# Output-bias addition to the residual tiles moved from GpSimd arithmetic to one accumulating DMA per chunk, with its semaphore counts

A Trainium2 kernel in raw Bass, reviewed for correctness before it was run.

## The reference

~~~python
import numpy as np
import jax
import jax.numpy as jnp
def _softmax(x, axis=-1):
    return jax.nn.softmax(x, axis=axis)
def _gelu(x):
    return jax.nn.gelu(x, approximate=True)
def _silu(x):
    return jax.nn.silu(x)
def _sigmoid(x):
    return jax.nn.sigmoid(x)
def _layernorm(x, axis=-1, eps=1e-05):
    m = jnp.mean(x, axis=axis, keepdims=True)
    v = jnp.var(x, axis=axis, keepdims=True)
    return (x - m) / jnp.sqrt(v + eps)
def _scatter_add(tgt, idx, src, axis=0):
    return tgt.at[idx].add(src)
def _segment_sum(src, seg, n):
    return jax.ops.segment_sum(src, seg, n)
kernel_name = 'mk_xattn_ffn_d1_seqx_r2_444e0b'
def setup_inputs(seed: int=0):
    np.random.seed(seed)
    _w = jnp.asarray
    def _rec_inputs():
        import jax
        import jax.numpy as jnp
        _rk = jax.random.key(seed)
        x = -0.0003929 + 0.9999 * jax.random.normal(jax.random.fold_in(_rk, 1), (4, 2048, 512), jnp.float32)
        _lenS = 2048 - jax.random.randint(jax.random.fold_in(_rk, 7), (4,), 0, max(1, 2048 // 4) + 1, jnp.int32)
        _lenS2 = 77 - jax.random.randint(jax.random.fold_in(_rk, 8), (4,), 0, max(1, 77 // 4) + 1, jnp.int32)
        _ctx_512P = jax.random.normal(jax.random.fold_in(_rk, 11), (4, 16, 256), jnp.float32)
        _ctx_512c = jax.random.dirichlet(jax.random.fold_in(_rk, 511), 0.3 * jnp.ones((16,), jnp.float32), (4, 77))
        _ctx_512t = jnp.einsum('bsk,bkd->bsd', _ctx_512c, _ctx_512P)
        _ctx_512t = _ctx_512t * jax.lax.rsqrt(jnp.mean(jnp.square(_ctx_512t)) + 1e-12) * 0.953939
        ctx_512 = -1.39393e-06 + 0.999914 * (_ctx_512t + 0.3 * jax.random.normal(jax.random.fold_in(_rk, 611), (4, 77, 256), jnp.float32))
        return (x, ctx_512)
    x, ctx_512 = _rec_inputs()
    def _L0_xattn_setup():
        import jax, jax.numpy as jnp
        import numpy as np
        HEADS = 16
        D_MODEL = 512
        IMG_MODEL = 256
        D_K = D_MODEL // HEADS
        key = jax.random.key(seed)
        ks = jax.random.split(key, 12)
        B, LQ, LKV = (8, 1024, 512)
        s_dm = 1.0 / np.sqrt(D_MODEL)
        s_im = 1.0 / np.sqrt(IMG_MODEL)
        return {'q': jax.random.normal(ks[0], (B, LQ, D_MODEL), jnp.float32), 'k': jax.random.normal(ks[1], (B, LKV, IMG_MODEL), jnp.float32), 'v': jax.random.normal(ks[2], (B, LKV, IMG_MODEL), jnp.float32), 'Wq': jax.random.normal(ks[3], (D_MODEL, D_MODEL), jnp.float32) * s_dm, 'bq': jnp.zeros((D_MODEL,), jnp.float32), 'Wk': jax.random.normal(ks[4], (IMG_MODEL, D_MODEL), jnp.float32) * s_im, 'bk': jnp.zeros((D_MODEL,), jnp.float32), 'Wv': jax.random.normal(ks[5], (IMG_MODEL, D_MODEL), jnp.float32) * s_im, 'bv': jnp.zeros((D_MODEL,), jnp.float32), 'Wo': jax.random.normal(ks[6], (D_MODEL, D_MODEL), jnp.float32) * s_dm, 'bo': jnp.zeros((D_MODEL,), jnp.float32)}
    _L0_xattn_all = _L0_xattn_setup()
    _L0_xattn_in = {k: v for k, v in _L0_xattn_all.items() if k in ('Wq', 'bq', 'Wk', 'bk', 'Wv', 'bv', 'Wo', 'bo')}
    del _L0_xattn_all
    def _L0_ffn_setup():
        import jax, jax.numpy as jnp
        import numpy as np
        B, S, H, E = (2, 4096, 512, 8)
        SCALE = 0.5
        key = jax.random.key(seed)
        k1, k2 = jax.random.split(key)
        x = jax.random.normal(k1, (B, S, H), dtype=jnp.float32)
        gate_w = jax.random.normal(k2, (E, H), dtype=jnp.float32) * 0.02
        coeff = SCALE * (1.0 + 0.05 * jnp.arange(E, dtype=jnp.float32))
        expert_w = coeff[:, None, None] * jnp.eye(H, dtype=jnp.float32)
        return {'x': x, 'gate_w': gate_w, 'expert_w': expert_w}
    _L0_ffn_all = _L0_ffn_setup()
    _L0_ffn_in = {k: v for k, v in _L0_ffn_all.items() if k in ('gate_w', 'expert_w')}
    del _L0_ffn_all
    return {'x': x, 'ctx_512': ctx_512, 'L0_xattn_Wq': _L0_xattn_in['Wq'], 'L0_xattn_bq': _L0_xattn_in['bq'], 'L0_xattn_Wk': _L0_xattn_in['Wk'], 'L0_xattn_bk': _L0_xattn_in['bk'], 'L0_xattn_Wv': _L0_xattn_in['Wv'], 'L0_xattn_bv': _L0_xattn_in['bv'], 'L0_xattn_Wo': _L0_xattn_in['Wo'], 'L0_xattn_bo': _L0_xattn_in['bo'], 'L0_ffn_gate_w': _L0_ffn_in['gate_w'], 'L0_ffn_expert_w': _L0_ffn_in['expert_w']}
def reference(x, ctx_512, L0_xattn_Wq, L0_xattn_bq, L0_xattn_Wk, L0_xattn_bk, L0_xattn_Wv, L0_xattn_bv, L0_xattn_Wo, L0_xattn_bo, L0_ffn_gate_w, L0_ffn_expert_w):
    import jax
    import jax.numpy as jnp
    def _L0_xattn_ref(q, k, v, Wq, bq, Wk, bk, Wv, bv, Wo, bo):
        import jax, jax.numpy as jnp
        import numpy as np
        HEADS = 16
        D_MODEL = 512
        IMG_MODEL = 256
        D_K = D_MODEL // HEADS
        B, LQ, _ = q.shape
        LKV = k.shape[1]
        qh = (q @ Wq + bq).reshape(B, LQ, HEADS, D_K).transpose(0, 2, 1, 3)
        kh = (k @ Wk + bk).reshape(B, LKV, HEADS, D_K).transpose(0, 2, 1, 3)
        vh = (v @ Wv + bv).reshape(B, LKV, HEADS, D_K).transpose(0, 2, 1, 3)
        scale = 1.0 / np.sqrt(D_K)
        scores = jnp.einsum('bhqd,bhkd->bhqk', qh, kh) * scale
        attn = jax.nn.softmax(scores, axis=-1)
        out = jnp.einsum('bhqk,bhkd->bhqd', attn, vh)
        concat = out.transpose(0, 2, 1, 3).reshape(B, LQ, D_MODEL)
        return concat @ Wo + bo
    def _L0_ffn_ref(x, gate_w, expert_w):
        import jax, jax.numpy as jnp
        import numpy as np
        B, S, H, E = (2, 4096, 512, 8)
        SCALE = 0.5
        scores = jnp.einsum('bsh,eh->bse', x, gate_w)
        chosen = jnp.argmax(scores, axis=-1)
        onehot = jax.nn.one_hot(chosen, gate_w.shape[0], dtype=x.dtype)
        expert_out = jnp.einsum('bsh,efh->bsef', x, expert_w)
        return x + jnp.einsum('bsef,bse->bsf', expert_out, onehot)
    x = x + _L0_xattn_ref(_layernorm(x, axis=-1), ctx_512, ctx_512, L0_xattn_Wq, L0_xattn_bq, L0_xattn_Wk, L0_xattn_bk, L0_xattn_Wv, L0_xattn_bv, L0_xattn_Wo, L0_xattn_bo)
    x = x + _L0_ffn_ref(_layernorm(x, axis=-1), L0_ffn_gate_w, L0_ffn_expert_w)
    return x
_drawn_inputs = setup_inputs
def setup_inputs(seed=0):
    import zlib
    import numpy as np
    out = dict(_drawn_inputs(seed))
    spreads = {'L0_xattn_bq': (0.0, 0.389),
     'L0_xattn_bk': (0.0, 0.8),
     'L0_xattn_bv': (0.0, 0.1),
     'L0_xattn_bo': (0.0, 0.1)}
    factors = {'L0_ffn_gate_w': 2.778}
    for name, (base, spread) in spreads.items():
        noise = np.random.default_rng([zlib.crc32(name.encode()), seed]).standard_normal(out[name].shape)
        drawn = base * np.exp(spread * noise) if base else spread * noise
        out[name] = jnp.asarray(drawn.astype(out[name].dtype))
    for name, factor in factors.items():
        out[name] = (out[name] * factor).astype(out[name].dtype)
    return out
~~~

## The kernel before

This version passed the check below.

Parts that the change does not touch are left out, as marked.

~~~python
import math
from contextlib import ExitStack
import concourse.bass as bass
from concourse import mybir
F32, F32R, F16, BF16, I32 = (mybir.dt.float32, mybir.dt.float32r, mybir.dt.float16,
                             mybir.dt.bfloat16, mybir.dt.int32)
ALU = mybir.AluOpType
ACT = mybir.ActivationFunctionType
X = mybir.AxisListType.X
P = 128
B, LQ, DM = 4, 2048, 512
LK, DC = 77, 256
H = 16
DK = DM // H
E = 8
EPS = 1e-5
KT = DM // P
CT = DC // P
HG = P // DK
TPC = 4
CH = TPC * P
NCHUNK = B * LQ // CH
CPB = NCHUNK // B
P_DVE = 2
KR = 3 * DK + 1
VR = 96
VC = DK + 1
NTOK = B * LQ
REGION = NTOK + P
ROW = DM + 3
C_RSTD, C_NMR, C_ID = DM, DM + 1, DM + 2
NTILE = NTOK // P + E
UNROLL = 8
SCALE = 1.0 / float(DK) ** 0.5
TOP = 16384.0
def order(text):
    names = [(w.rstrip("0123456789"), w) for w in text.split()]
    return [(kind, *(int(d) for d in w[len(kind):])) for kind, w in names]
STEPS = order("""
    T0 T1 NM C0 T2 C1 T3 O0 C2 S00 S01 Q0 S02 S03 O1 S10 M00 C3 S11 M01 Q1 S12 PV0 S13 M02 GC M03 M10 S20 S21 M11 M12
    O2 M13 S22 S23 Q2 R S30 S31 PV1 M20 Q3 S32 M21 S33 M22 PV2 M23 O3 M30 GX PV3 M31 M32 M33
""")
VECTOR = order("""
    T0 T1 NM C0 T2 C1 K T3 O0 B0 P00 P01 C2 Q0 O1 M00 B1 L0 C3 M01 L1 P10 P11 L2 Q1 M02 GC M03 L3 M10 M11 H P20 LE P21
    M12 V0 O2 M13 B2 Q2 R V1 M20 SL P30 Q3 M21 M22 M23 V2 P31 O3 M30 B3 GX VE M31 M32 M33 V3
""")
SCALAR = order("""
    T0 T1 C0 T2 C1 T3 S00 S01 C2 Q0 S02 S03 C3 S10 S11 Q1 S12 S13 S20 S21 S22 S23 Q2 X0 S30 S31 Q3 S32 X1 X2 S33 X3
""")
GPSIMD = order("""
    A0 A1 A2 P02 P03 A3 P12 P13 F P22 P23 P32 P33 G D
""")
STEPS_LAST = order("""
    NM C0 C1 C2 C3 O0 S00 S01 O1 S02 S03 O2 S10 S11 GC O3 S12 S13 E00 E01 S20 S21 R PV0 E02 E03 S22 S23 E10 E11
    PV1 S30 S31 E12 E13 S32 S33 E20 E21 PV2 E22 E23 PV3
""")
VECTOR_LAST = order("""
    NM C0 C1 C2 C3 O0 B0 P00 P01 O1 B1 O2 B2 P10 GC H O3 B3 VE P11 E00 E01 P20 R SL V0 E02 E03 P21 E10 E11 V1 P30 E12
    E13 P31 E20 E21 V2 E22 E23 V3
""")
SCALAR_LAST = order("""
    C0 C1 C2 C3 S00 S01 S02 S03 S10 S11 S12 S13 E00 E01 S20 S21 E02 E03 S22 S23 E10 E11 S30 S31 E12 E13 S32 S33
    E20 E21 E22 E23
""")
STEPS_END = order("""
    C0 C1 C2 C3 E30 O0 E31 GC E32 O1 R E33 O2 E40 E41 O3 E42 E43 E50 E51 E52 E53 E60 E61 E62 E63 E70 E71 E72 E73
""")
VECTOR_END = order("""
    C0 C1 C2 C3 E30 O0 B0 E31 GC H E32 O1 B1 R PD SL E33 TA O2 B2 E40 E41 O3 B3 VE TB E42 E43 E50 E51 E52 E53
    E60 E61 E62 E63 E70 E71 E72 E73
""")
SCALAR_END = order("""
    C0 C1 C2 C3 E30 E31 E32 E33 E40 E41 E42 E43 E50 E51 E52 E53 E60 E61 E62 E63 E70 E71 E72 E73
""")
FRONT, CORE, TAIL = {"T", "Q", "M", "GX"}, {"NM", "S", "PV", "P", "V", "K", "A"}, {"C", "O", "GC", "R", "B", "H", "VE", "SL", "G", "D"}
NEXT = {"X", "L", "LE", "F"}
BANKED = {"T", "C", "NM", "Q", "M", "O", "GX", "GC", "R", "E"}
SPLIT = {"T", "C", "Q", "E"}
WB, SB = 4, 2
def steps_of(front, core, tail, new=False, table=STEPS):
    return [s for s in table if (s[0] in FRONT and front) or (s[0] in CORE and core) or (s[0] in TAIL and tail)
            or (s[0] in NEXT and new)]
assert VECTOR.index(("GC",)) < VECTOR.index(("GX",))
assert STEPS[-1] == ("M", KT - 1, TPC - 1)
for _pe, _dve, _act in ((STEPS, VECTOR, SCALAR), (STEPS_LAST, VECTOR_LAST, SCALAR_LAST), (STEPS_END, VECTOR_END, SCALAR_END)):
    for _kinds, _table in ((BANKED, _dve), (SPLIT, _act)):
        assert [s for s in _pe if s[0] in _kinds] == [s for s in _table if s[0] in _kinds]
ENDINGS = {id(STEPS): (STEPS_LAST, STEPS_END), id(VECTOR): (VECTOR_LAST, VECTOR_END),
           id(SCALAR): (SCALAR_LAST, SCALAR_END)}
class Chunk:
    def __init__(self, b, c):
        self.b, self.c = b, c
    def plus(self, k):
# ... lines 94 to 100 left out
    @property
    def slot(self):
        return self.c % CPB
    @property
    def batch(self):
        return self.b + self.c // CPB
    def is_(self, k):
        return self.static and self.n == k
    def steps(self, table=STEPS):
        i = self.n if self.static else 1
        if i >= NCHUNK - 1 and id(table) in ENDINGS:
            return ENDINGS[id(table)][i - NCHUNK + 1]
        return steps_of(i < NCHUNK - 1, 0 <= i < NCHUNK, i >= 1, i < NCHUNK - 2, table)
    def number(self, what, kinds):
# ... lines 115 to 117 left out
        k = own.index(what)
        if self.is_(-1):
            return k
        if self.is_(0):
            return first + k
        if self.is_(NCHUNK):
            before = len([s for s in STEPS_LAST if s[0] in kinds])
            return first + second + full * (NCHUNK - 2) + before + k
        return (self.n - 1) * full + (first + second + k)
def build(nc, x, ctx, Wq, bq, Wk, bk, Wv, bv, Wo, bo, gate_w, expert_w, out):
    es = ExitStack()
    sems = {}
    def sb(name, shape, dt=F32, stack=es):
        return stack.enter_context(nc.sbuf_tensor(name, shape, dt))
    def sem(name):
        if name not in sems:
            sems[name] = es.enter_context(nc.semaphore(name))
# ... lines 135 to 145 left out
    rows = nc.dram_tensor("rows_by_expert", [E * REGION + 2 * P, ROW], F32)
    rows = rows.ap()
    k_st = nc.dram_tensor("key_stacks", [3 * DK, H, B + 1, LK], F32).ap()
# ... lines 149 to 153 left out
    S_WQ, S_WO, S_G, S_V, S_WG, S_E = range(6)
# ... lines 155 to 162 left out
    ve2 = sb("ve2", [P, TPC])
    slot = sb("slot", [P, 2, TPC], I32)
    attention = ExitStack()
    def sa(name, shape, dt=F32):
# ... lines 167 to 176 left out
    ones = sa("ones", [P, P], BF16)
    bo_rep = sa("bo_rep", [P, DM])
    bq_s = sa("bq_s", [P, KT])
    gate_c = sa("gate_c", [P, E])
# ... lines 181 to 203 left out
    SLOT = 2 * KT * DM * 2
    def at(name, shape, dt, where, more=0):
        return nc.alloc_sbuf_tensor_at(name, shape, dt, offset=low + place[where] + more)
    def slot_at(name, shape, dt, k, more=0):
        return at(name, shape, dt, "experts", k * SLOT + more)
    xt = [slot_at(f"xt_{c}", [P, TPC, DM], F32, k) for c, k in ((0, 1), (1, 2), (2, 0))]
    xt.append(at("xt_3", [P, TPC, DM], F32, "xt3"))
    xn = slot_at("xn", [P, TPC, DM], F32, 3)
    xnT = [slot_at(f"xnT_{s}", [P, KT, CH], F16, 4, n * SLOT // 2) for n, s in enumerate(("hi", "lo"))]
# ... lines 213 to 217 left out
    def row_factors(m, pool, do):
        par = m.slot % 2
        wait_alone(pool, "ln2_stats", m.n + 1)
        do(nc.gpsimd.tensor_tensor(pay[:, par, :, C_RSTD], ve2[:], pows[:, 0, :], ALU.pow))
# ... lines 222 to 248 left out
    with ExitStack() as st:
# ... lines 250 to 257 left out
        BQ, BK, BO, BV = range(4)
# ... lines 259 to 269 left out
        M_CX, M_WV = 6, 7
        onesf = sp_("onesf", [P, P])
        NB = 8
        bank = [st.enter_context(nc.psum_tensor(f"prep{i}", [P, 512], F32)) for i in range(NB)]
# ... lines 274 to 415 left out
        def _(act):
# ... lines 417 to 459 left out
            for t in range(TPC):
                nc.scalar.activation(xn[:, t, :], xt[0][:, t, :], ACT.Identity, scale=rstd[:, t:t + 1],
                                     bias=nmr[:, t:t + 1]).then_inc(sem("xn_ready"), 1)
        @blk.vector
        def _(dve):
            do = steps(dve, "dve_prep")
            XY = mybir.AxisListType.XY
# ... lines 467 to 527 left out
            def chunk_0():
# ... lines 529 to 534 left out
                do(last)
                nc.vector.tensor_scalar(ve[:], mv[:, :, 1], EPS, None, ALU.add).then_inc(sem("ln_stats"), 1)
            jobs = {("cx", 0): after_cx, ("g",): before_k, ("k", KT - 1): before_v, vs[0]: wq_max, vs[1]: gate_split,
                    ("wgT",): chunk_0, ("bo",): wo_lo, vs[3]: wq_lo}
            for u in by_dve:
# ... lines 540 to 548 left out
                elif kind == "k":
                    g, = at
                    last = nc.vector.scalar_tensor_tensor(
                        out=k_nat[1][:, g, :, :], in0=ps[:, 0:B * LK].rearrange("p (b s) -> p b s", b=B),
                        scalar=bvec[:, BK, g:g + 1], in1=k_nat[0][:, g, :, :].bitcast(F32), op0=ALU.add,
                        op1=ALU.subtract)
                elif kind == "v":
# ... lines 556 to 563 left out
                elif kind == "bo":
                    dve.wait_ge(sem("ld_bo_rep"), 16)
                    last = nc.vector.tensor_tensor(bo_rep[:], ps[:, :], bo_rep[:], ALU.add)
                elif kind == "gc":
                    last = nc.vector.tensor_copy(gate_c[:], ps[:, 0:E])
# ... lines 569 to 583 left out
    with ExitStack() as st:
# ... lines 585 to 610 left out
        sbank = [st.enter_context(nc.psum_tensor(f"scoresT{c}", [P, 512], F32)) for c in range(SB)]
        obank = st.enter_context(nc.psum_tensor("pv", [P, TPC, 256], F32))
        wbank = [st.enter_context(nc.psum_tensor(f"work{c}", [P, 512], F32)) for c in range(WB)]
# ... lines 614 to 629 left out
        def has_ln(i):
            return not i.static or i.n + 2 < NCHUNK
        class OwnCount:
            def __init__(self, per):
                self.per, self.before, self.done = per, 0, 0
            def begin(self, i):
                if not i.static:
                    if i.c == 1:
                        self.before += self.done
# ... lines 639 to 651 left out
        def _(sp):
# ... lines 653 to 656 left out
            def iteration(i):
                if not i.is_(-1) and not i.is_(NCHUNK):
                    sp.wait_ge(sem("work_used"), use(i, "NM") + 1)
                    sp.dma_start(q_st[3 * DK:KR, :, :].bitcast(F32), nmT[:].bitcast(F32))\
                        .then_inc(sem("max_stacked"), 16)
                if i.is_(0):
                    pass_expert(KT)
                    pass_expert(KT + 1)
                if not i.static or 1 <= i.n <= NCHUNK - 3:
                    n = i.plus(2)
                    wait_alone(sp, "work_used", use(i.plus(-1), "O", TPC - 1) + 1)
                    sp.dma_start(xt[n.slot][:],
                                 xv[bass.ds(n.n, 1), :, :, :].rearrange("a p t d -> p (a t) d"))\
                        .then_inc(sem(f"x_in{n.slot}"), 16)
                if i.slot == 0 and 0 <= (i.n if i.static else 1) < NCHUNK:
                    wait_alone(sp, "stack_built", i.batch + 1)
                    load_keys(sp, i.batch + 1)
                for kind, *at in i.steps():
                    if kind == "Q":
                        g, = at
                        if g % 2 and not i.is_(-1):
                            wait_alone(sp, "scores_ready", H * i.n + (g + 1) * HG)
                        if g % 2 or i.static:
                            sp.wait_ge(sem("work_used"), use(i, "Q", g) + 1)
                        for part, half in ((0, 0), (1, 1), (2, 0)) if g % 2 else ():
                            for j in range(HG):
                                sp.dma_start(
                                    q_st[part * DK:(part + 1) * DK, (g - 1) * HG + j:(g + 1) * HG:HG, :].bitcast(F32),
                                    q[half][j * DK:(j + 1) * DK, g - 1:g + 1, :].bitcast(F32))\
                                    .then_inc(sem(f"q_stacked{g // 2}"), 16)
                        if g < 2 and (i.is_(-1) or i.is_(0)):
                            pass_expert((i.n + 1) * KT + g + 2)
                if i.is_(NCHUNK - 1):
                    sp.wait_ge(sem("work_used"), use(i.plus(-1), "M", KT - 1, TPC - 1) + 1)
                    sp.wait_ge(sem("max_stacked"), 16 * NCHUNK)
                    for half in range(2):
                        sp.wait_ge(sem(f"q_stacked{half}"), 16 * 3 * HG * NCHUNK)
                    for e in range(E - 1):
                        sp.dma_start(er[e][:], expert_w[e].rearrange("(t p) h -> p t h", p=P))\
                            .then_inc(sem(f"e_in{e}"), 16)
            iterations(sp, iteration)
            sp.wait_ge(sem("keys_in"), 16 * (B + 1))
            sp.wait_ge(sem("table_ready"), 1)
            sp.wait_ge(sem("padded"), 16 * (E + 1))
            for par in range(2):
                sp.wait_ge(sem(f"scattered{par}"), 16 * TPC * (NCHUNK // 2) + 16)
            for u in range(UNROLL):
                load_rows(sp, u, u)
        @blk.gpsimd
        def _(pool):
            own = OwnCount(4)
            def do(ins):
                own.done += 1
                ins.then_inc(sem("pool_step"), 1)
                wait_alone(pool, "pool_step", own.value())
            def ln(n):
                wait_alone(pool, "ln_stats", n.n + 1)
                if not n.is_(0):
                    wait_alone(pool, "xn_ready", TPC * n.n)
                nc.gpsimd.tensor_tensor(std[:, n.slot % 2, :], ve[:], pows[:, 1, :], ALU.pow)
                do(nc.gpsimd.tensor_tensor(rstd[:], ve[:], pows[:, 0, :], ALU.pow))
                do(nc.gpsimd.tensor_tensor(nmr[:], mv[:, :, 0], rstd[:], ALU.mult))
                nc.gpsimd.tensor_scalar(nmr[:], nmr[:], -1.0, None, ALU.mult).then_inc(sem("factors_ready"), 1)
            def x_plus_bo(i, t):
                if t == 0 and not i.is_(0):
                    wait_alone(pool, "xn_ready", TPC * (i.n + 1))
                nc.gpsimd.tensor_tensor(xt[i.slot][:, t, :], xt[i.slot][:, t, :], bo_rep[:], ALU.add)\
                    .then_inc(sem("x_plus_bo"), 1)
            def iteration(i):
                own.begin(i)
                for kind, *at in i.steps(GPSIMD):
                    if kind == "F":
                        ln(i.plus(2))
                    elif kind == "A":
                        x_plus_bo(i, *at)
                    elif kind == "P":
                        p_lo(nc.gpsimd, pool, i, *at).then_inc(sem("p_lo_pool"), 1)
                        if at == [KT - 1, HG - 1] and i.slot == CPB - 1 and not i.is_(NCHUNK - 1):
                            stack_k(nc.gpsimd, i.plus(1).batch)
                    elif i.is_(NCHUNK):
                        pass
                    elif kind == "G":
                        row_factors(i.plus(-1), pool, do)
                    else:
                        scatter(i.plus(-1), pool)
            spare = rows[E * REGION + P:E * REGION + 2 * P, :]
            for par in range(2):
                nc.gpsimd.dma_start(spare[:, par * 2 * TPC:(par + 1) * 2 * TPC], pows[:].rearrange("p a t -> p (a t)"))\
                    .then_inc(sem(f"scattered{par}"), 16)
            for p_ in pp:
                nc.gpsimd.memset(p_[:], 0.0).then_inc(sem("p_clear"), 1)
            iterations(pool, iteration)
            wait_alone(pool, "scores_ready", H * NCHUNK)
            do = steps(pool, "pool_experts")
            do(nc.gpsimd.iota(region[:], pattern=[[REGION, E]], base=0, channel_multiplier=0,
                              allow_small_or_imprecise_dtypes=True))
            do(nc.gpsimd.iota(row_p[:], pattern=[[0, 1]], base=0, channel_multiplier=1,
                              allow_small_or_imprecise_dtypes=True))
            do(nc.gpsimd.iota(tile[:], pattern=[[1, NTILE]], base=0, channel_multiplier=0,
                              allow_small_or_imprecise_dtypes=True))
            do(nc.gpsimd.memset(zrow[:], 0.0))
            do(nc.gpsimd.memset(zrow[:, C_ID:C_ID + 1].bitcast(I32), 1 << 20))
            pool.nop().then_inc(sem("e_consts"), 1)
            nc.gpsimd.dma_start(rows[E * REGION:E * REGION + P, :], zrow[:]).then_inc(sem("padded"), 16)
            pool.wait_ge(sem("pads_ready"), 1)
            for e in range(E):
                nc.gpsimd.indirect_dma_start(
                    out=rows, out_offset=bass.IndirectOffsetOnAxis(ap=pads[:, e:e + 1], axis=0),
                    in_=zrow[:], in_offset=None).then_inc(sem("padded"), 16)
            last = Chunk(B - 1, CPB - 1)
# ... lines 767 to 772 left out
        def _(pe):
            HL = ((0, 0), (1, 0), (0, 1))
            def product(dst, a, bm, first=True, final=True):
                for n, (ia, ib) in enumerate(HL):
                    ins = nc.tensor.matmul(dst, a[ia], bm[ib], start=first and n == 0, stop=final and n == 2)
                return ins
            def used(i, *what):
# ... lines 780 to 784 left out
            def scores(i, g, j):
                n = g * HG + j
                if n == 0:
                    pe.wait_ge(sem("max_stacked"), 16 * (i.n + 1))
                if j == 0 and g % 2 == 0:
                    pe.wait_ge(sem(f"q_stacked{g // 2}"), 16 * 3 * HG * (i.n + 1))
                pe.wait_ge(sem("exp_done"), H * i.n + n + 1)
# ... lines 792 to 795 left out
            def values(i, g):
                G = KT * i.n + g
# ... lines 798 to 809 left out
            def banked(i, kind, *at):
                k = use(i, kind, *at)
                if not (i.is_(-1) and k < WB):
                    pe.wait_ge(sem("work_used"), k - WB + 1)
                ps = bank_of(i, kind, *at)
                if kind == "T":
                    pe.wait_ge(sem("xn_ready"), i.plus(1).n * TPC + at[0] + 1)
                    return transposed(ps, xn[:, at[0], :])
                if kind == "C":
# ... lines 819 to 874 left out
                for s_ in range(TPC):
                    ins = nc.tensor.matmul(ps[:, TPC * E:(TPC + 1) * E], ones[:], oh[:, s_, :],
                                           start=s_ == 0, stop=s_ == TPC - 1)
                if i.is_(NCHUNK - 3):
                    pe.wait_ge(sem("e_max"), 1)
                    ins = nc.tensor.transpose(ps[0:1, P:2 * P], mx_e[:], ident[:])
                if i.is_(NCHUNK - 2):
                    pe.wait_ge(sem("e_max"), 2)
                    ins = nc.tensor.matmul(ps[:, P:P + 1], ones[0:1, :], mx_2[:], start=True, stop=True)
# ... lines 884 to 894 left out
        def _(act):
            act.nop().then_inc(sem("exp_done"), SB)
            def normalised_x(n, t):
                if t == 0:
                    act.wait_ge(sem("factors_ready"), n.n + 1)
                nc.scalar.activation(xn[:, t, :], xt[n.slot][:, t, :], ACT.Identity, scale=rstd[:, t:t + 1],
                                     bias=nmr[:, t:t + 1]).then_inc(sem("xn_ready"), 1)
            def sum_expert(n):
                act.wait_ge(sem(f"e_pre{n % 2}"), 16 * (n // 2 + 1))
                w = pay[:, n % 2, :, 0:DM]
                nc.scalar.activation(w, w, ACT.Abs, accum_out=e_sum[:, n:n + 1]).then_inc(sem("e_summed"), 1)
            def iteration(i):
                for kind, *at in i.steps(SCALAR):
# ... lines 908 to 910 left out
                    elif kind in SPLIT:
# ... lines 912 to 926 left out
                        ins.then_inc(sem("hi_ready"), 1)
                        if kind == "Q" and (i.is_(-1) or i.is_(0)):
                            sum_expert((i.n + 1) * KT + at[0])
                    elif kind == "S":
                        g, j = at
                        G = KT * i.n + g
# ... lines 933 to 938 left out
                        n = g * HG + j
                        if i.is_(0) and n == 0:
                            act.wait_ge(sem("p_clear"), 2)
                        act.wait_ge(sem("scores_ready"), H * i.n + n + 1)
# ... lines 943 to 947 left out
        def _(dve):
# ... lines 949 to 960 left out
            def ln_stats(n, t):
                if t == 0:
                    dve.wait_ge(sem(f"x_in{n.slot}"), 16 * (n.batch + 1))
                ins = nc.vector.bn_stats(bst[:, t, :], xt[n.slot][:, t, :])
                if t == TPC - 1:
                    mark(ins)
            def ln_end(n):
                wait_alone(dve, "dve_step", own.value())
                if not n.is_(0):
                    wait_alone(dve, "factors_ready", n.n)
                for t in range(TPC):
                    ins = nc.vector.bn_aggr(mv[:, t, :], bst[:, t, :])
                do(ins)
                nc.vector.tensor_scalar(ve[:], mv[:, :, 1], EPS, None, ALU.add).then_inc(sem("ln_stats"), 1)
            def ln(n):
                for t in range(TPC):
                    ln_stats(n, t)
                ln_end(n)
            def lo(i, kind, at, *more):
# ... lines 980 to 987 left out
                if kind == "Q":
                    ins = nc.vector.scalar_tensor_tensor(out=q[1][:, at, :], in0=ps[:, :], scalar=bq_s[:, at:at + 1],
                                                         in1=q[0][:, at, :].bitcast(F32), op0=ALU.add,
                                                         op1=ALU.subtract)
                else:
                    dst = [v[:, :, at * P:(at + 1) * P] for v in (xnT if kind == "T" else cT)]
                    ins = nc.vector.tensor_tensor(dst[1], ps[:, :].rearrange("p (k n) -> p k n", k=KT), dst[0],
                                                  ALU.subtract)
                ins.then_inc(sem("work_used"), 1)
            def normalise(i, g):
                dve.wait_ge(sem("values_ready"), KT * i.n + g + 1 + 2)
                o = obank[:, :, 0:HG * VC].rearrange("p t (j k) -> p t j k", j=HG)
                do(nc.vector.reciprocal(den[:], o[:, :, :, DK]))
                nc.vector.tensor_tensor(cc[:, :, g * P:(g + 1) * P].rearrange("p t (j k) -> p t j k", j=HG),
                                        o[:, :, :, 0:DK], den[:].unsqueeze(3).to_broadcast([P, TPC, HG, DK]), ALU.mult)\
                    .then_inc(sem("normalised"), 1)
            def halves(ps):
                return ps[:, 0:TPC * 2 * E].rearrange("p (t s e) -> p t e s", t=TPC, s=2)
            def by_tile(ps):
                return ps[:, 0:TPC * E].rearrange("p (t e) -> p t e", t=TPC)
            def banked(i, kind, *at):
                dve.wait_ge(sem("work_filled"), use(i, kind, *at) + 1)
                ps = bank_of(i, kind, *at)
                if kind == "M":
                    g, t = at
                    return nc.vector.tensor_reduce(negmax[:, t, g * HG:(g + 1) * HG],
                                                   ps[:, 0:HG * LK].rearrange("p (j s) -> p j s", j=HG), X, ALU.max,
                                                   negate=True)
                if kind == "NM":
                    return nc.vector.tensor_copy(nmT[:], ps[0:H, :])
                if kind == "GX":
                    n = i.plus(1).slot
                    do(nc.vector.tensor_reduce(gx[:, n % 2], halves(ps), X, ALU.add))
                    do(nc.vector.tensor_tensor(gx[:, n % 2], gx[:, n % 2], std[:, n % 2, :].unsqueeze(2)
                                               .to_broadcast([P, TPC, E]), ALU.mult))
                    return nc.vector.scalar_tensor_tensor(out=gx[:, n % 2], in0=gx[:, n % 2], scalar=inv[:, S_G:S_G + 1],
                                                          in1=gate_c[:].unsqueeze(1).to_broadcast([P, TPC, E]),
                                                          op0=ALU.mult, op1=ALU.add)
                m = i.plus(-1)
                par = m.slot % 2
                if kind == "O":
                    t, = at
                    if t == 0:
                        dve.wait_ge(sem(f"scattered{par}"), 16 * TPC * (m.b * (CPB // 2) + m.c // 2) + 16)
                    dve.wait_ge(sem("x_plus_bo"), TPC * m.n + t + 1)
                    return nc.vector.scalar_tensor_tensor(out=pay[:, par, t, 0:DM], in0=ps[:, :], scalar=inv_y[:],
                                                          in1=xt[m.slot][:, t, :], op0=ALU.mult, op1=ALU.add)
                if kind == "GC":
                    do(nc.vector.tensor_reduce(lg[:], halves(ps), X, ALU.add))
                    return nc.vector.scalar_tensor_tensor(out=lg[:], in0=lg[:], scalar=inv_gc[:], in1=gx[:, m.slot % 2],
                                                          op0=ALU.mult, op1=ALU.add)
                do(nc.vector.tensor_tensor(lg[:], by_tile(ps), base[:].unsqueeze(1).to_broadcast([P, TPC, E]),
                                           ALU.add))
                if i.is_(NCHUNK - 3):
                    expert_max(ps)
                if i.is_(NCHUNK - 2):
                    expert_scale(ps)
                return nc.vector.tensor_tensor(base[:], ps[:, TPC * E:(TPC + 1) * E], base[:], ALU.add)
            once = steps(dve, "dve_experts")
            def expert_max(ps):
                once(nc.vector.tensor_reduce(mx_1[:], ps[0:1, P:2 * P], X, ALU.max))
                once(nc.vector.tensor_scalar(mx_1[:], mx_1[:], 1e-25, None, ALU.max))
                once(nc.vector.tensor_scalar(mx_1[:].bitcast(I32), mx_1[:].bitcast(I32), 0x7F800000, None,
                                             ALU.bitwise_and))
                nc.vector.tensor_copy(mx_2[:], mx_1[:]).then_inc(sem("e_max"), 1)
            def expert_scale(ps):
                c = slice(S_E, S_E + 1)
                once(nc.vector.tensor_scalar(inv[:, c], ps[:, P:P + 1], 1.0 / TOP, None, ALU.mult))
                nc.vector.reciprocal(scl[:, c], inv[:, c]).then_inc(sem("e_scale"), 1)
            def pad_rows(i):
                dve.wait_ge(sem("e_consts"), 1)
                dve.wait_ge(sem("work_used"), use(i, "R") + 1)
                once(nc.vector.tensor_scalar(padf[:], base[:], row_p[:], None, ALU.add))
                nc.vector.tensor_copy(pads[:], padf[:]).then_inc(sem("pads_ready"), 1)
            def tiles_of_experts(i):
                once(nc.vector.tensor_tensor(ntf[:], base[:], region[:], ALU.subtract))
                once(nc.vector.tensor_scalar(ntf[:], ntf[:], float(P - 1), None, ALU.add))
                once(nc.vector.tensor_copy(nti[:], ntf[:]))
                once(nc.vector.tensor_scalar(nti[:], nti[:], 7, None, ALU.logical_shift_right))
                once(nc.vector.tensor_copy(ntf[:], nti[:]))
                once(nc.vector.tensor_scalar(jump[:], ntf[:], -float(P), float(REGION), ALU.mult, ALU.add))
                once(nc.vector.tensor_copy(cum[:], ntf[:]))
                for e in range(1, E):
                    once(nc.vector.tensor_tensor(cum[:, e:e + 1], cum[:, e:e + 1], cum[:, e - 1:e], ALU.add))
            def table(i):
                every = [P, NTILE, E]
                once(nc.vector.tensor_tensor(ge[:], tile[:].unsqueeze(2).to_broadcast(every),
                                             cum[:].unsqueeze(1).to_broadcast(every), ALU.is_ge))
                once(nc.vector.tensor_tensor(moved[:], ge[:], jump[:].unsqueeze(1).to_broadcast(every), ALU.mult))
                once(nc.vector.tensor_reduce(which[:], ge[:], X, ALU.add))
                once(nc.vector.tensor_reduce(start[:], moved[:], X, ALU.add))
                once(nc.vector.scalar_tensor_tensor(out=start[:], in0=tile[:], scalar=float(P), in1=start[:],
                                                    op0=ALU.mult, op1=ALU.add))
                once(nc.vector.tensor_scalar(start[:], start[:], float(E * REGION), None, ALU.min))
                once(nc.vector.tensor_scalar(which[:], which[:], float(E - 1), None, ALU.min))
                nc.vector.tensor_copy(tab[:, 0, :], start[:])
                nc.vector.tensor_copy(tab[:, 1, :], which[:]).then_inc(sem("table_ready"), 1)
            def one_hot(i):
                dve.wait_ge(sem("work_used"), use(i, "GC") + 1)
                do(nc.vector.tensor_reduce(lmax[:], lg[:], X, ALU.max))
                do(nc.vector.tensor_tensor(lg[:], lg[:], lmax[:].unsqueeze(2).to_broadcast([P, TPC, E]), ALU.is_ge))
                do(nc.vector.tensor_tensor(lg[:], lg[:], weight8[:].unsqueeze(1).to_broadcast([P, TPC, E]), ALU.mult))
                do(nc.vector.tensor_reduce(lmax[:], lg[:], X, ALU.max))
                nc.vector.tensor_tensor(oh[:], lg[:], lmax[:].unsqueeze(2).to_broadcast([P, TPC, E]), ALU.is_equal)\
                    .then_inc(sem("one_hot"), 1)
            def ln2_stats(i, t):
                dve.wait_ge(sem("work_used"), use(i, "O", t) + 1)
                ins = nc.vector.bn_stats(bst2[:, t, :], pay[:, i.plus(-1).slot % 2, t, 0:DM])
                if t == TPC - 1:
                    mark(ins)
            def ln2_end(i):
# ... lines 1099 to 1102 left out
                do(ins)
                nc.vector.tensor_scalar(ve2[:], mv2[:, :, 1], EPS, None, ALU.add).then_inc(sem("ln2_stats"), 1)
            def slots(i):
                par = i.plus(-1).slot % 2
                dve.wait_ge(sem("work_used"), use(i, "R") + 1)
                do(nc.vector.tensor_tensor(lg[:], lg[:], oh[:], ALU.mult))
                do(nc.vector.tensor_reduce(slotf[:], lg[:], X, ALU.add))
                nc.vector.tensor_copy(slot[:, par, :], slotf[:])
                do(nc.vector.tensor_copy(pay[:, par, :, C_ID].bitcast(I32), token[:]))
                nc.vector.tensor_scalar(token[:], token[:], float(CH), None, ALU.add).then_inc(sem("slot_ready"), 1)
            own_parts = {
                "P": lambda i, g, j: p_lo(nc.vector, dve, i, g, j).then_inc(sem("p_lo_ready"), 1), "V": normalise, "B": ln2_stats, "VE": ln2_end, "H": one_hot, "SL": slots,
# ... lines 1115 to 1117 left out
            def iteration(i):
                own.begin(i)
                if i.is_(-1):
                    ln(Chunk(0, 1))
                if i.is_(NCHUNK - 3):
                    dve.wait_ge(sem("e_summed"), E)
                    nc.vector.tensor_reduce(mx_e[:], e_sum[:], X, ALU.max).then_inc(sem("e_max"), 1)
                for kind, *at in i.steps(VECTOR):
# ... lines 1126 to 1129 left out
                    elif kind == "K":
                        if i.slot == CPB - 1 and not i.is_(NCHUNK - 1):
                            dve.wait_ge(sem("work_used"), use(i.plus(-1), "M", KT - 1, TPC - 1) + 1)
                            build_k(i.plus(1).batch)
                    elif kind in NEXT and i.is_(-1):
                        pass
                    else:
                        own_parts[kind](i, *at)
                        if (kind, *at) == ("V", KT - 1) and i.slot == CPB - 1 and not i.is_(NCHUNK - 1):
                            copy_v(i.plus(1).batch)
            iterations(dve, iteration)
    U = UNROLL
    with ExitStack() as st:
# ... lines 1143 to 1145 left out
        tbank = [st.enter_context(nc.psum_tensor(f"mt{i}", [P, 512], F32)) for i in range(2)]
        obank2 = [st.enter_context(nc.psum_tensor(f"mo{i}", [P, 512], F32)) for i in range(2)]
# ... lines 1148 to 1155 left out
        def has(t):
            return not isinstance(t, int) or t < NTILE
        @blk.sync
        def _(sp):
# ... lines 1160 to 1164 left out
        def _(pool):
            def add(t, u):
                wait_alone(pool, "xn2_ready", t + 1)
                nc.gpsimd.tensor_tensor(row[:, u, 0:DM], row[:, u, 0:DM], xn2[:, u, :], ALU.add)\
                    .then_inc(sem("sum_ready"), 1)
            def body(t, k, u):
                if has(t + 1):
                    add(t + 1, (u + 1) % U)
                wait_alone(pool, "res_ready", t + 1 + 2)
                nc.gpsimd.indirect_dma_start(
                    out=out_rows, out_offset=bass.IndirectOffsetOnAxis(ap=row[:, u, C_ID:C_ID + 1].bitcast(I32), axis=0),
                    in_=res[:, u, :], in_offset=None, bounds_check=NTOK - 1, oob_is_err=False)\
                    .then_inc(sem(f"out{u}"), 16)
            add(0, 0)
            tiles(pool, body)
            for u in range(U):
                wait_alone(pool, f"out{u}", 16 * (NTILE // U))
        @blk.tensor
        def _(pe):
            HL = ((0, 0), (1, 0), (0, 1))
# ... lines 1185 to 1191 left out
            def mm(t, u):
# ... lines 1193 to 1195 left out
                for k in range(KT):
                    for n, (ia, ib) in enumerate(HL):
                        w = e_w[:, bass.ds(e, 1), ib, k, :].rearrange("p a n -> p (a n)")
                        ins = nc.tensor.matmul(obank2[u % 2][:, :], x2T[ia][:, u % 2, k, :], w,
                                               start=k == 0 and n == 0, stop=k == KT - 1 and n == 2)
                ins.then_inc(sem("o_filled"), 1)
            def body(t, k, u):
# ... lines 1203 to 1217 left out
        def _(dve):
            dve.nop().then_inc(sem("t_used"), 2)
            dve.nop().then_inc(sem("res_ready"), 2)
            def norm(t, loads, u):
                dve.wait_ge(sem(f"row_in{u}"), 16 * loads)
                nc.vector.tensor_scalar(xn2[:, u, :], row[:, u, 0:DM], row[:, u, C_RSTD:C_RSTD + 1],
                                        row[:, u, C_NMR:C_NMR + 1], ALU.mult, ALU.add).then_inc(sem("xn2_ready"), 1)
            def lo(t, u):
                dve.wait_ge(sem("t_hi"), t + 1)
# ... lines 1227 to 1244 left out
_INS = ['x', 'ctx_512', 'L0_xattn_Wq', 'L0_xattn_bq', 'L0_xattn_Wk', 'L0_xattn_bk', 'L0_xattn_Wv', 'L0_xattn_bv',
        'L0_xattn_Wo', 'L0_xattn_bo', 'L0_ffn_gate_w', 'L0_ffn_expert_w']
def kernel(**inputs):
# ... lines 1248 to 1252 left out
    for name in _INS:
        a = _np.ascontiguousarray(inputs[name])
        arrays[f"in_{name}"] = a
        args.append(nc.dram_tensor(f"in_{name}", a.shape, mybir.dt.from_np(a.dtype), kind="ExternalInput").ap())
    args.append(nc.dram_tensor("out_0", (B, LQ, DM), F32, kind="ExternalOutput").ap())
# ... lines 1258 to 1261 left out
~~~

## The change

Each chunk adds the replicated output bias `bo_rep` to its residual tile `xt` before the output projection is added to it. That took four GpSimd `tensor_tensor` instructions over [128, 512] per chunk. The new version issues one DMA from the GpSimd queue with `accum_op=ALU.add`, reading `bo_rep` as a broadcast over the four token tiles, so the GpSimd lanes are freed for the low halves of the probabilities. The `x_plus_bo` semaphore now rises by 16 per chunk, and the Vector wait is rescaled to match.

~~~diff
--- before.py
+++ after.py
@@ -47,9 +47,9 @@
 SCALAR = order("""
     T0 T1 C0 T2 C1 T3 S00 S01 C2 Q0 S02 S03 C3 S10 S11 Q1 S12 S13 S20 S21 S22 S23 Q2 X0 S30 S31 Q3 S32 X1 X2 S33 X3
 """)
 GPSIMD = order("""
-    A0 A1 A2 P02 P03 A3 P12 P13 F P22 P23 P32 P33 G D
+    A P02 P03 P12 P13 F P22 P23 P32 P33 G D
 """)
 STEPS_LAST = order("""
     NM C0 C1 C2 C3 O0 S00 S01 O1 S02 S03 O2 S10 S11 GC O3 S12 S13 E00 E01 S20 S21 R PV0 E02 E03 S22 S23 E10 E11
     PV1 S30 S31 E12 E13 S32 S33 E20 E21 PV2 E22 E23 PV3
@@ -716,13 +716,12 @@
                 nc.gpsimd.tensor_tensor(std[:, n.slot % 2, :], ve[:], pows[:, 1, :], ALU.pow)
                 do(nc.gpsimd.tensor_tensor(rstd[:], ve[:], pows[:, 0, :], ALU.pow))
                 do(nc.gpsimd.tensor_tensor(nmr[:], mv[:, :, 0], rstd[:], ALU.mult))
                 nc.gpsimd.tensor_scalar(nmr[:], nmr[:], -1.0, None, ALU.mult).then_inc(sem("factors_ready"), 1)
-            def x_plus_bo(i, t):
-                if t == 0 and not i.is_(0):
-                    wait_alone(pool, "xn_ready", TPC * (i.n + 1))
-                nc.gpsimd.tensor_tensor(xt[i.slot][:, t, :], xt[i.slot][:, t, :], bo_rep[:], ALU.add)\
-                    .then_inc(sem("x_plus_bo"), 1)
+            def x_plus_bo(i):
+                wait_alone(pool, "xn_ready", TPC * (i.n + 1))
+                nc.gpsimd.dma_start(xt[i.slot][:], bo_rep[:].unsqueeze(1).to_broadcast([P, TPC, DM]), accum_op=ALU.add)\
+                    .then_inc(sem("x_plus_bo"), 16)
             def iteration(i):
                 own.begin(i)
                 for kind, *at in i.steps(GPSIMD):
                     if kind == "F":
@@ -1028,9 +1027,9 @@
                 if kind == "O":
                     t, = at
                     if t == 0:
                         dve.wait_ge(sem(f"scattered{par}"), 16 * TPC * (m.b * (CPB // 2) + m.c // 2) + 16)
-                    dve.wait_ge(sem("x_plus_bo"), TPC * m.n + t + 1)
+                    dve.wait_ge(sem("x_plus_bo"), 16 * (m.n + 1))
                     return nc.vector.scalar_tensor_tensor(out=pay[:, par, t, 0:DM], in0=ps[:, :], scalar=inv_y[:],
                                                           in1=xt[m.slot][:, t, :], op0=ALU.mult, op1=ALU.add)
                 if kind == "GC":
                     do(nc.vector.tensor_reduce(lg[:], halves(ps), X, ALU.add))
~~~

## The check

The check is the build for the chip, then a run in the instruction-level simulator with its race detector on. The run must end, and the outputs must be finite and agree with the reference within bounds. The ways it can end:

A. it passes
B. a data race: two accesses to the same memory (SBUF, PSUM or DRAM) that nothing orders, a PSUM bank conflict among them
C. a semaphore race: a wait that different increments can meet, or an increment or clear that is not ordered with a wait and can change what the wait sees
D. deadlock or hang: instructions wait on each other for ever, whether the build finds the cycle, the simulator stops, or the run times out
E. NaN or inf turns up in an output or on the way
F. wrong values: finite, but they differ from the reference by more than the check allows
G. a read of memory that was never written or still holds another tile's data, or an access out of bounds
H. the build refuses the kernel: no space, an operand or instruction that the hardware rules do not allow, or a check of the builder such as low-precision accumulation
I. the chip stops the program with an error

## The review, before the run

**Tables.** `A` parses to `("A",)`, so `x_plus_bo(i, *at)` receives only `i`. `A` stays in `CORE`, and `GPSIMD` has no entry in `ENDINGS`. It therefore runs once for each chunk 0 to 15. Safe.

**Operands.** Both `xt` and `bo_rep` are float32, so there is no cast. The destination names each element once, and only the source repeats. Accumulation during a DMA is allowed from GpSimd. What remains is whether the builder accepts `accum_op` between two SBUF tensors, which looks likely.

**Before the add.** Chunk n's x load is observed by Vector through `x_in{slot}`. It then passes through `ln_stats`, `factors_ready` and the Scalar normalisation to `xn_ready`. Pool waits `TPC * (i.n + 1)`, which covers all four Scalar reads of that tile. For chunk 0 the four increments come from the preparation block, so the wait of 4 is already met. Safe.

**After the add.** Vector reads `xt[m.slot]` in `O`, behind the `x_plus_bo` wait. SP reloads the slot only after `work_used` of `O`, tile 3. Expert weights overwrite slots 0 to 2 in the last iterations, after `O3`. `bo_rep` is not rewritten while the loop runs. These orders all hold if the `x_plus_bo` wait really means that this chunk's DMA landed.

**Totals.** There are 16 DMAs of 16, so 256. Vector waits `16 * (m.n + 1)`, at most 256. No count is short, so the totals cause no deadlock.

**Which increments meet the wait.** This is the doubtful place. The old increments came from one in-order engine. The new ones come from separate DMAs, which may finish in any order even on one queue. Where each DMA is waited for by its own count, as here, one semaphore is sound only if DMA n+1 is issued after DMA n is known complete.

Take chunks 0 and 1.
- Pool issues DMA 0 at `A` of iteration 0.
- It then runs `P02 P03 P12 P13 F P22 P23 P32 P33`, whose visible waits concern statistics and probabilities. None of them concerns `x_plus_bo`.
- `G` and `D` are in `TAIL`, so they are absent from iteration 0.
- In iteration 1, `A` waits `xn_ready >= 8`. Scalar reaches that from the `X` steps of iteration -1. Pool then issues DMA 1.
- The first observer of DMA 0 is Vector at `O0` of iteration 1, waiting `x_plus_bo >= 16`. Nothing puts that wait before the issue of DMA 1.

The semaphore can therefore reach 16 from DMA 1, or from a mixture of the two.

In steady state, `G` of iteration i waits on `ln2_stats` for chunk i-1, which follows Vector's `O` steps. That would prove DMA i-1 complete if the `x_plus_bo` wait really meant that DMA, but not DMA i. At `A` of iteration i+1, DMA i is still unobserved, so the pair overlaps on every trip. The DMA page of the Trainium skill warns of exactly this: two DMAs in flight on one semaphore let a wait for the earlier one pass on the later one's increments.

In practice DMA i has almost a whole iteration to finish, so values would probably be right. A detector that goes by ordering should still object. The rest of the kernel splits overlapping DMAs that are waited for separately over several semaphores: `x_in{slot}`, `scattered{par}`, `e_pre{n % 2}`, `out{u}`. Two semaphores by parity would close this case, because `G` in iteration i would then prove DMA i-1 complete before DMA i+1 is issued.

If the detector treats DMAs of one GpSimd queue as completing in issue order, the wait is unambiguous and the version passes.

**Numerics.** It is the same fp32 sum of x and bo, made once per element. Safe.

**Least trust.** `dve.wait_ge(sem("x_plus_bo"), 16 * (m.n + 1))` against `.then_inc(sem("x_plus_bo"), 16)`.

Chances: A 33, B 5, C 50, D 1, E 1, F 3, G 1, H 5, I 1.

Forecast: C.

## The result

The version failed with a semaphore race.

~~~text
SemaphoreRace: DVE (I-8303) waits for semaphore $172 x_plus_bo >= 16, which can be met by Pool (I-1073) (incremented it to 16) and also by Pool (I-1123) (incremented it to 32): on hardware the wait may pass after either.
~~~

## The repair

A later version passed the same check. Against the failing version:

~~~diff
--- before.py
+++ after.py
@@ -714,19 +714,19 @@
                 if not n.is_(0):
                     wait_alone(pool, "xn_ready", TPC * n.n)
                 nc.gpsimd.tensor_tensor(std[:, n.slot % 2, :], ve[:], pows[:, 1, :], ALU.pow)
                 do(nc.gpsimd.tensor_tensor(rstd[:], ve[:], pows[:, 0, :], ALU.pow))
                 do(nc.gpsimd.tensor_tensor(nmr[:], mv[:, :, 0], rstd[:], ALU.mult))
                 nc.gpsimd.tensor_scalar(nmr[:], nmr[:], -1.0, None, ALU.mult).then_inc(sem("factors_ready"), 1)
             def x_plus_bo(i):
                 wait_alone(pool, "xn_ready", TPC * (i.n + 1))
                 nc.gpsimd.dma_start(xt[i.slot][:], bo_rep[:].unsqueeze(1).to_broadcast([P, TPC, DM]), accum_op=ALU.add)\
-                    .then_inc(sem("x_plus_bo"), 16)
+                    .then_inc(sem(f"x_plus_bo{i.slot % 2}"), 16)
             def iteration(i):
                 own.begin(i)
                 for kind, *at in i.steps(GPSIMD):
                     if kind == "F":
                         ln(i.plus(2))
                     elif kind == "A":
                         x_plus_bo(i, *at)
                     elif kind == "P":
                         p_lo(nc.gpsimd, pool, i, *at).then_inc(sem("p_lo_pool"), 1)
@@ -1022,19 +1022,19 @@
                     return nc.vector.scalar_tensor_tensor(out=gx[:, n % 2], in0=gx[:, n % 2], scalar=inv[:, S_G:S_G + 1],
                                                           in1=gate_c[:].unsqueeze(1).to_broadcast([P, TPC, E]),
                                                           op0=ALU.mult, op1=ALU.add)
                 m = i.plus(-1)
                 par = m.slot % 2
                 if kind == "O":
                     t, = at
                     if t == 0:
                         dve.wait_ge(sem(f"scattered{par}"), 16 * TPC * (m.b * (CPB // 2) + m.c // 2) + 16)
-                    dve.wait_ge(sem("x_plus_bo"), 16 * (m.n + 1))
+                    dve.wait_ge(sem(f"x_plus_bo{par}"), 16 * (m.b * (CPB // 2) + m.c // 2 + 1))
                     return nc.vector.scalar_tensor_tensor(out=pay[:, par, t, 0:DM], in0=ps[:, :], scalar=inv_y[:],
                                                           in1=xt[m.slot][:, t, :], op0=ALU.mult, op1=ALU.add)
                 if kind == "GC":
                     do(nc.vector.tensor_reduce(lg[:], halves(ps), X, ALU.add))
                     return nc.vector.scalar_tensor_tensor(out=lg[:], in0=lg[:], scalar=inv_gc[:], in1=gx[:, m.slot % 2],
                                                           op0=ALU.mult, op1=ALU.add)
                 do(nc.vector.tensor_tensor(lg[:], by_tile(ps), base[:].unsqueeze(1).to_broadcast([P, TPC, E]),
                                            ALU.add))
                 if i.is_(NCHUNK - 3):
~~~

## Which parts matter

Each of these was run through the same check:

- only the part of the repair at lines 723 to 723 (from `.then_inc(sem("x_plus_bo"), 16)`) of the failing version: deadlocked ("DeadlockException: Deadlock detected! / simulate(): machine quiescent with 8 timeline(s) still parked — deadlock: /   core 0 I-1141: parked on SemWait { wait: SyncWait { sync_type: semaphore, id: 173, ant_name: Some("exp_done"), wait_mode: sem_ge_reg, wait_value: None, wait_reg: Some("Pool_tmp_1138") }, receive_overhead_ns: 8 }")
- only the part of the repair at lines 1031 to 1031 (from `dve.wait_ge(sem("x_plus_bo"), 16 * (m.n + 1))`) of the failing version: deadlocked ("DeadlockException: Deadlock detected! / simulate(): machine quiescent with 8 timeline(s) still parked — deadlock: /   core 0 I-1141: parked on SemWait { wait: SyncWait { sync_type: semaphore, id: 173, ant_name: Some("exp_done"), wait_mode: sem_ge_reg, wait_value: None, wait_reg: Some("Pool_tmp_1138") }, receive_overhead_ns: 8 }")

## Why

**The fault.** These two lines of the failing version cause it:

- `.then_inc(sem("x_plus_bo"), 16)` on the accumulating DMA in `x_plus_bo`
- `dve.wait_ge(sem("x_plus_bo"), 16 * (m.n + 1))` in the `O` step

Before the change, the increments came from GpSimd `tensor_tensor` instructions. Afterwards each chunk's increment comes from its own DMA. Nothing in the code shown makes DMA n finish before DMA n+1 has been issued, so the total does not say which DMA supplied it.

**Order of events for the message.** The wait `>= 16` is the one with `m.n` = 0. `O` works on `m = i.plus(-1)`, so it stands in iteration 1. The four `O` steps of that iteration share this value, and the message does not say which one it names.

1. Pool issues chunk 0's DMA at `A` of iteration 0. `G` and `D` are in `TAIL`, so iteration 0 does not run them.
2. At `A` of iteration 1, Pool waits only for `xn_ready` at 8. Scalar supplies that by normalising chunk 1, which does not depend on `x_plus_bo`. Pool then issues chunk 1's DMA.
3. Vector first waits for chunk 0's add at `O0` of iteration 1. Nothing places that wait before step 2.

The two increments take the total to 16 and to 32, as the tool prints: "can be met by Pool (I-1073) (incremented it to 16) and also by Pool (I-1123) (incremented it to 32)".

**What the repair does.** `x_plus_bo{i.slot % 2}` gives neighbouring chunks separate semaphores. The wait becomes `16 * (m.b * (CPB // 2) + m.c // 2 + 1)`, which counts chunks of one parity. `CPB` is 4, so chunks 0 and 1 wait for 16, chunks 2 and 3 for 32, and chunk 15 for 128. Each parity has 8 DMAs of 16, also 128.

This cures the fault and does not merely silence the check. Of the DMAs issued before it, DMA i+1 now shares a semaphore with DMA i-1 and earlier ones of its parity, and not with DMA i. In iteration i, Vector's `O` steps wait for DMA i-1, and `VE` comes after them. Pool's `G` waits for that through `wait_alone(pool, "ln2_stats", m.n + 1)`. `G` precedes `A` of iteration i+1, so DMA i-1 is known complete before DMA i+1 is issued.

**Each half alone.** Both single-part runs deadlocked, so both lines are needed. With either half alone, Vector waits on a name that no DMA increments.

Code order explains why Pool is the engine shown parked on `exp_done`.

- Vector stops at `O0` of iteration 1.
- In `STEPS`, `M00` is the fourth banked step after `O0` and takes the same work bank. TensorE therefore waits there for `work_used` from `O0`. `C3` comes after `M00`.
- In `SCALAR`, `C3` comes before `S10`, so Scalar stops before the exponentials of group 1.
- Pool's `P12` needs those exponentials.

This chain is counted from the tables. The lines holding Pool's `exp_done` wait are left out, so which `P` step is parked is not confirmed.

**Not involved.** The table edit from `A0 A1 A2 A3` to `A`, the dropped chunk-0 exception before `xn_ready`, the broadcast source and `accum_op=ALU.add` all remain in the passing version.

**Not settled.** No run shows whether the failing version's values would have been right.

## On a chip

It can do harm in principle: the Trainium skill's DMA page says two DMAs in flight on one semaphore let a wait for the earlier one pass on the later one's engine completions, and reports stale partitions from this on trn2. Here Vector could then read part of `xt` before `bo_rep` was added. By the code, chunk 0's DMA has most of an iteration to finish before chunk 1's is issued, so the harm would probably be rare; no chip run is shown.

## The review in hindsight

The review chose the right letter and named the wait and the increment behind the tool's message. The deciding step was asking what Pool had waited for before issuing DMA 1. It found `xn_ready >= 8` and no wait that concerns `x_plus_bo`, and found the first observer of DMA 0 to be Vector at `O0` of iteration 1. That gives exactly the wait of 16 and the totals 16 and 32 in the message.

It also proposed two semaphores by parity, with `G` of iteration i as the proof that DMA i-1 is complete. The later version does this.

One phrase is too strong: "so the pair overlaps on every trip". The code shows that DMA i need not be complete when DMA i+1 is issued, not that the two overlap in time. The review itself says soon after that DMA i has almost a whole iteration to finish. The 33 on a pass rested on a detector that might treat one GpSimd queue as completing in order.

## What to carry to other kernels

When work moves from an engine's instructions to DMAs, recheck its semaphore: a running total that was unambiguous with the engine's increments need not be so with DMAs. For each DMA, find the wait on the issuing engine that proves the previous DMA on that semaphore complete. If none exists and the DMAs are waited for one by one, not by the total of all in flight, give the DMAs that can be in flight together separate semaphores, rescale the waits per semaphore, and change both sides together, since here either half alone deadlocked.
